# A change to a kernel

A Trainium2 kernel in raw Bass. Each change is traced through the code before it is run; then its result is given, and at the end why.

## The inputs

From the reference program:

~~~python
kernel_name = 'mk_cond_seq_d2_seqx_r4_1e7ce3'
~~~

The reference program's inputs, by name, type and shape:

~~~text
x: float32 [8, 256, 256]
cond_1024: float32 [8, 256]
mask_BxSxSx11_ik0: int32 [8, 256, 256, 11]
L0_cond_W_self: float32 [256, 512]
L0_cond_b_self: float32 [256]
L0_cond_w_bias: float32 [11]
L0_cond_b_bias: float32 []
L0_cond_Wq: float32 [2, 256, 256]
L0_cond_bq: float32 [2, 256]
L0_cond_Wk: float32 [2, 256, 256]
L0_cond_bk: float32 [2, 256]
L0_cond_Wout: float32 [2, 16, 16, 256]
L0_cond_bout: float32 [2, 256]
L1_cond_Wm: float32 [256, 1536]
L1_cond_bm: float32 [1536]
L1_cond_Lam_re: float32 [64]
L1_cond_Lam_im: float32 [64]
L1_cond_B_re: float32 [64, 256]
L1_cond_B_im: float32 [64, 256]
L1_cond_C_re: float32 [256, 64]
L1_cond_C_im: float32 [256, 64]
L1_cond_D_diag: float32 [256]
L1_cond_log_step: float32 [64]
L1_cond_Wc: float32 [256, 512]
L1_cond_bc: float32 [512]
L1_cond_W1: float32 [256, 1024]
L1_cond_b1: float32 [1024]
L1_cond_W2: float32 [1024, 256]
L1_cond_b2: float32 [256]
~~~

## The kernel

This version passes the check below. Parts that the changes do not touch are left out, as marked.

~~~python
from contextlib import ExitStack
import numpy as np
import concourse.bass as bass
from concourse import mybir
F32 = mybir.dt.float32
F32R = mybir.dt.float32r
I32 = mybir.dt.int32
ALU = mybir.AluOpType
ACT = mybir.ActivationFunctionType
AX_X = mybir.AxisListType.X
P = 128
B = 8
N = 256
F = 256
KT = F // P
NT = N // P
D = 2
H = 16
G = F // H
M = 20
# ... lines 21 to 31 stand in the diff
S = 64
FF = 4 * F
FT = FF // P
# ... lines 35 to 41 left out
PI2_H = 6.28125
PI2_M = 1.93500518798828125e-3
# ... lines 44 to 51 stand in the diff
C_ROW = C_SIGN + 1
C_ONE = C_ROW + P
C_BIASROW = C_ONE + GR
# ... lines 55 to 62 stand in the diff
    rep = c[:, C_REP:C_REP + D * HM].reshape(P, D, H, M)
    for d in range(D):
# ... lines 65 to 86 stand in the diff
    c[0, C_ROW + 64] = c[0, C_ROW + 96] = 1
    c[:, C_ONE:C_ONE + GR] = 1
    c[64, C_BIASROW] = c[96, C_BIASROW] = 1
    return c
def build(nc, dram):
    ctx = ExitStack()
    with ctx:
        def sb(name, shape, dt=F32):
            return ctx.enter_context(nc.sbuf_tensor(name, shape, dt))
        def sem(name):
            return ctx.enter_context(nc.semaphore(name))
        def f32(ap):
            return ap.bitcast(F32)
        const = sb("const", [P, C_END])
# ... lines 101 to 107 stand in the diff
        wself, wselfq = (stage[:, 3, k * KT * F:(k + 1) * KT * F].rearrange("p (k n) -> p k n", k=KT)
                         for k in range(2))
        w1 = stage[:, 0:2].rearrange("p a (b n) -> p (a b) n", n=FF)
        w2 = stage[:, 2:4].rearrange("p a (b n) -> p (a b) n", n=F)
        wself_h, wself_l = sb("wself_h", [P, KT, F], F32R), sb("wself_l", [P, KT, F], F32R)
        wq_h, wq_l = sb("wq_h", [P, KT, D * F], F32R), sb("wq_l", [P, KT, D * F], F32R)
        gl_h, gl_l = sb("gl_h", [P, FT, N], F32R), sb("gl_l", [P, FT, N], F32R)
        wk_h, wk_l, wout_h, wout_l = (g[:, k * FT // 2:(k + 1) * FT // 2].rearrange("p (k a) n -> p k (a n)", k=KT)
# ... lines 116 to 118 left out
        NMOD = 8 * KT
# ... lines 120 to 126 left out
        small = sb("small", [P, 2 * D * KT + NMOD + FT + 2 * KT])
        bq, bk, bmod, b12 = (small[:, a:b] for a, b in (
            (0, D * KT), (D * KT, 2 * D * KT), (2 * D * KT, 2 * D * KT + NMOD),
            (2 * D * KT + NMOD, 2 * D * KT + NMOD + FT + 2 * KT)))
        lbias = sb("lbias", [P, L + 1])
        wbias, bbias = lbias[:, 0:L], lbias[:, L:L + 1]
        xkv = sb("xkv", [P, KT, KV])
        xkv_h, xkv_l = sb("xkv_h", [P, KT, KV], F32R), sb("xkv_l", [P, KT, KV], F32R)
# ... lines 135 to 144 stand in the diff
        bri = sb("bri", [P, 2, F])
        bw = sb("bw", [P, 2, F])
# ... lines 147 to 151 left out
        mod = sb("mod", [P, NMOD, B])
# ... lines 153 to 162 left out
        count = sb("count", [P, NT * D * M])
        weighed = sb("weighed", [P, NT * D * M, L])
        vbias = sb("vbias", [P, NT * D * M])
        masked = sb("masked", [P, NT * D * M])
# ... lines 167 to 179 stand in the diff
        cur_g = sb("cur_g", [P, 4])
        st = sb("st", [P, 2, NT, 6])
        mv = sb("mv", [P, 2, NT, 2])
        rstd = sb("rstd", [P, 2, NT])
        veps = sb("veps", [P, 2, NT])
# ... lines 185 to 190 stand in the diff
        bu = sb("bu", [P, 2, N])
        zin = sb("zin", [P, N])
# ... lines 193 to 202 left out
        ps = ctx.enter_context(nc.psum_tensor("ps", [P, 8, 512], F32))
        ROWS, FEAT, SCORE, PROB, B6, B7 = 0, 1, 2, 4, 6, 7
        VO = PROB, B7
# ... lines 206 to 209 left out
        s_const, s_wselfq, s_rows, s_small, s_lam, s_bri, s_cri, s_wmod = (sem(n) for n in (
            "const_loaded", "wselfq_loaded", "rows_loaded", "small_loaded", "lam_loaded", "b_loaded",
            "c_loaded", "wmod_loaded"))
        s_cond, s_const_late = sem("cond_loaded"), sem("const_late_loaded")
        split_order = ("wself", "xkv", "wk", "wq", "wout", "w1", "w2")
        loaded = {n: sem(n + "_loaded") for n in split_order}
        high = sem("high_parts")
        low, low_mlp = sem("low_parts"), sem("low_parts_mlp")
        at = {n: k + 1 for k, n in enumerate(split_order)}
        parts = {"wself": (wself, wself_h, wself_l), "xkv": (xkv, xkv_h, xkv_l), "wk": (wk, wk_h, wk_l),
                 "wq": (wq, wq_h, wq_l), "wout": (wout, wout_h, wout_l), "w1": (w1, w1_h, w1_l),
                 "w2": (w2, w2_h, w2_l)}
        cleared, consts_r, cond_ready, qw_ready, kv_sums, nzkv_ready = (sem(n) for n in (
# ... lines 223 to 230 stand in the diff
        tables_step, weights_step = sem("tables_step"), sem("weights_step")
        gelu_table = sem("gelu_table_loaded")
        turn_parts, b_scales = sem("turn_parts_ready"), sem("b_scales_ready")
        s_xT, s_x, s_adj, s_out = (sem(n) for n in ("xT_loaded", "x_loaded", "adj_loaded", "out_stored"))
        x_high, x_low = sem("x_high"), sem("x_low")
        row_sums, nz_ready, feat_ready, feat_h, feat_l = (sem(n) for n in (
            "row_sums", "nz_ready", "feat_ready", "feat_h_ready", "feat_l_ready"))
        q_ready, q_copied = sem("q_ready"), sem("q_copied")
# ... lines 239 to 245 stand in the diff
            "pt_ready", "pt_copied", "attended", "y_ready"))
        cur_a_s, cur_f_s, cur_g_s = sem("cur_a_ready"), sem("cur_f_ready"), sem("cur_g_ready")
        stats_s, mv_s, veps_s, rstd_s, mrs_s, ln_s, lnt_ready = ([sem(f"{n}_{k}") for k in range(2)] for n in (
            "stats_ready", "mean_var_ready", "var_eps_ready", "rstd_ready", "mean_rstd_ready", "ln_ready",
            "lnt_ready"))
        u_ready, gdu_ready, bu_ready, bu_turned, zin_s, z_s, cz_s, c_ready, a_ready, at_ready = (sem(n) for n in (
            "u_ready", "gdu_ready", "bu_ready", "bu_turned", "scan_input", "scanned", "z_turned",
            "c_ready", "a_ready", "at_ready"))
        y2_ready, y2_copied, m_ready, m_hs, m_ls, h_ready, gelu_s, gl_hs, gl_ls = (sem(n) for n in (
            "y2_ready", "y2_copied", "m_ready", "m_h_ready", "m_l_ready", "h_ready", "gelu_done", "gelu_h_ready",
            "gelu_l_ready"))
        ff_ready, ff_copied, fft_ready, res_ready = (sem(n) for n in (
# ... lines 258 to 260 left out
        def waited(eng, signal, value):
            if not (isinstance(value, int) and value <= 0):
                eng.wait_ge(signal, value)
        def stepper(eng, chain):
            count = {}
            def step(ins, signal=chain):
                count[signal.name] = count.get(signal.name, 0) + 1
                ins.then_inc(signal, 1)
# ... lines 269 to 275 stand in the diff
            turn_c(B - 1)
        @block.sync
        def _(sp):
            def load_xT(u):
                waited(sp, x_low, u)
                sp.dma_start(xT[:], dram["xT"][bass.ds(u, 1)].rearrange("b p k n -> (b p) k n")).then_inc(s_xT, 16)
            def load_adj(u):
                waited(sp, counted, u)
                waited(sp, label_floats, u)
                sp.dma_start(adj[:], dram["adj"][bass.ds(u, 1)].rearrange("b p t l -> (b p) t l")).then_inc(s_adj, 16)
# ... lines 286 to 291 stand in the diff
                    .then_inc(s_out, 16)
            for signal, count in ((ff_copied, KT), (ff_ready, KT), (res_ready, 1), (s_out, 16)):
                sp.sem_inc(signal, GIVEN * count)
            sp.dma_start(lam[:], dram["lam"]).then_inc(s_lam, 16)
            sp.dma_start(wself[:], dram["wself"]).then_inc(loaded["wself"], 16)
            sp.dma_start(xkv[:], dram["xkv"]).then_inc(loaded["xkv"], 16)
            load_xT(0)
            sp.dma_start(const[:, 0:C_LATE], dram["const"][:, 0:C_LATE]).then_inc(s_const, 16)
            sp.dma_start(wk[:], dram["wk"]).then_inc(loaded["wk"], 16)
            load_adj(0)
            sp.dma_start(wq[:], dram["wq"]).then_inc(loaded["wq"], 16)
            sp.dma_start(wout[:], dram["wout"]).then_inc(loaded["wout"], 16)
# ... lines 304 to 325 stand in the diff
            sp.wait_ge(s_out, 16 * (GIVEN + B))
        @block.gpsimd
        def _(pool):
# ... lines 329 to 343 left out
            def x_parts(u):
                pool.wait_ge(x_high, u + 1)
                pool.tensor_tensor(x_l[:], xT[:], f32(x_h[:]), ALU.subtract).then_inc(x_low, 1)
            def label_weights(u):
# ... lines 348 to 366 stand in the diff
                                   ALU.mult).then_inc(probs_ready, 1)
            def rstd_of(u, k):
# ... lines 369 to 374 left out
            def take_s5_params(u):
                waited(pool, a_ready, KT * u)
                pool.tensor_copy(cur_a[:], par_a[:, bass.ds(u, 1), :].rearrange("p b k -> p (b k)"))\
                    .then_inc(cur_a_s, 1)
            def take_mlp_params(u):
                waited(pool, m_ready, KT * u)
# ... lines 381 to 386 left out
            def skip_term(u):
                pool.wait_ge(u_ready, KT * u + KT)
                pool.tensor_tensor(gdu[:], uT[:], cur_a[:, 6:6 + KT].unsqueeze(2).broadcast_to([P, KT, N]), ALU.mult)\
                    .then_inc(gdu_ready, 1)
            def turn(un, ua, ub, uc):
                take_s5_params(ub)
# ... lines 393 to 399 stand in the diff
                probabilities(ua, 0)
                probabilities(ua, 1)
                rstd_of(ub, 1)
                if un is not None:
# ... lines 404 to 413 left out
            step(pool.memset(addn[:], 0.0), cleared)
# ... lines 415 to 420 stand in the diff
            exp_steps(dt, ls, 10)
# ... lines 422 to 425 left out
            step(pool.tensor_scalar(n, n, ROUND, None, ALU.subtract))
            for part in (PI2_H, PI2_M, PI2_L):
                step(pool.tensor_scalar(w, n, part, None, ALU.mult))
                step(pool.tensor_tensor(th, th, w, ALU.subtract))
            step(pool.tensor_scalar(r, th, 1.0 / TWO_PI, None, ALU.mult))
            step(pool.tensor_scalar(fh, r, 4096.0, ROUND, ALU.mult, ALU.add))
            step(pool.tensor_scalar(fh, fh, ROUND, 1.0 / 4096, ALU.subtract, ALU.mult))
# ... lines 433 to 441 stand in the diff
            value_blocks(0)
# ... lines 443 to 447 left out
            step(pool.tensor_scalar(nr, nr, 1.0, None, ALU.subtract))
# ... lines 449 to 457 left out
            step(pool.tensor_tensor(ki, ki, e, ALU.subtract))
# ... lines 459 to 462 left out
            step(pool.tensor_tensor(kis, ki, sign, ALU.mult))
# ... lines 464 to 470 stand in the diff
            skip_term(0)
            pool.wait_ge(high, at["w2"])
            pool.tensor_tensor(w2_l[:], w2[:], f32(w2_h[:]), ALU.subtract).then_inc(low_mlp, 1)
# ... lines 474 to 481 left out
        def _(act):
# ... lines 483 to 486 left out
            def label_float(u):
                act.wait_ge(s_adj, 16 * u + 16)
                waited(act, label_sums, u)
                act.activation(weighed[:], adj[:], ACT.Copy).then_inc(label_floats, 1)
            def features_high(u):
                act.wait_ge(feat_ready, u + 1)
                act.activation(sf_h[:], bank(FEAT, KT, N), ACT.Copy).then_inc(feat_h, 1)
            def queries(u, d):
                act.wait_ge(q_ready, D * u + d + 1)
                for k in range(KT):
                    act.activation(qT[:, d, k], bank(ROWS + d, KT, N)[:, k], ACT.Identity,
                                   bias=bq[:, d * KT + k:d * KT + k + 1]).then_inc(q_copied, 1)
            def additive(u):
                act.wait_ge(addt_ready, u + 1)
                act.activation(addT[:], bank(PROB + 1, NT, P), ACT.Copy).then_inc(addt_copied, 1)
            def exponentials(u, t):
                act.wait_ge(shifted_s, NT * u + t + 1)
# ... lines 504 to 510 stand in the diff
                for k in range(KT):
                    act.activation(uT[:, k], bank(B6, KT, N)[:, k], ACT.Identity, bias=cur_a[:, 2 + k:3 + k],
                                   scale=cur_a[:, k:k + 1]).then_inc(u_ready, 1)
            def mlp_input(u):
                act.wait_ge(lnt_ready[1], u + 1)
                act.wait_ge(cur_f_s, u + 1)
                waited(act, m_ls, KT * u)
                for k in range(KT):
                    act.activation(mt[:, k], bank(B6, KT, N)[:, k], ACT.Identity, bias=cur_f[:, 2 + k:3 + k],
                                   scale=cur_f[:, k:k + 1]).then_inc(m_ready, 1)
            def load_gelu_table(u):
                waited(act, gelu_table, u)
                act.activation(table_use[:], const[:, 0:1], ACT.Gelu_apprx_tanh).then_inc(gelu_table, 1)
            def gelus(u, q):
                if q == 0:
                    act.wait_ge(ff_ready, KT * (GIVEN + u))
                act.wait_ge(h_ready, FT // 2 * u + q + 1)
                for k in (2 * q, 2 * q + 1):
                    act.activation(gl[:, k], bank((PROB, B7)[q % 2], 2, N)[:, k % 2], ACT.Gelu_apprx_tanh,
                                   bias=b12[:, k:k + 1]).then_inc(gelu_s, 1)
                act.wait_ge(gelu_s, FT * u + 2 * q + 2)
                act.activation(gl_h[:, 2 * q:2 * q + 2], gl[:, 2 * q:2 * q + 2], ACT.Copy).then_inc(gl_hs, 1)
            def mlp_output(u):
                act.wait_ge(cur_g_s, u + 1)
                for k in range(KT):
# ... lines 536 to 544 stand in the diff
                act.activation(y2_kept[:], y2[:], ACT.Copy).then_inc(y2_copied, 1)
# ... lines 546 to 584 left out
            act.dma_start(wselfq[:], dram["wselfq"]).then_inc(s_wselfq, 16)
            act.dma_start(condT[:], dram["condT"]).then_inc(s_cond, 16)
            act.dma_start(rows[:], dram["rows"]).then_inc(s_rows, 16)
            act.dma_start(small[:], dram["small"]).then_inc(s_small, 16)
            act.dma_start(lbias[:], dram["lbias"].broadcast_to([P, L + 1])).then_inc(s_small, 16)
# ... lines 590 to 593 left out
            act.dma_start(bri[:], dram["b_ri"]).then_inc(s_bri, 16)
            act.dma_start(cri[:], dram["c_ri"]).then_inc(s_cri, 16)
            act.wait_ge(skv_ready, 1)
            act.activation(skv_h[:], bank(SCORE, KT, KV), ACT.Copy).then_inc(skv_hs, 1)
            high_part("wq")
# ... lines 599 to 609 stand in the diff
            additive(0)
            exponentials(0, 0)
# ... lines 612 to 648 stand in the diff
        @block.tensor
        def _(pe):
            def three(out, wh, wl, xh, xl, first, last):
                pe.matmul(out, wh, xh, start=first, stop=False, skip_group_check=True)
                pe.matmul(out, wh, xl, start=False, stop=False, skip_group_check=True)
                return pe.matmul(out, wl, xh, start=False, stop=last, skip_group_check=True)
            def rowsums(u):
                pe.wait_ge(x_high, u + 1)
                pe.wait_ge(x_low, u + 1)
                waited(pe, q_copied, D * KT * u)
                for k in range(KT):
                    for part in (x_h, x_l):
                        last = pe.matmul(bank(ROWS, N), ones_r[:], part[:, k], start=k == 0 and part is x_h,
# ... lines 662 to 670 left out
            def condition_part(u):
                pe.wait_ge(nz_ready, u + 1)
                for f in range(KT):
                    last = pe.matmul(bank(FEAT, KT, N)[:, f], qw[:, f * P:(f + 1) * P], nz[:], start=False,
                                     stop=f == KT - 1, skip_group_check=True)
                last.then_inc(feat_ready, 1)
            def queries(u, d):
# ... lines 678 to 680 left out
                for f in range(KT):
                    cols = slice(d * F + f * P, d * F + (f + 1) * P)
                    for k in range(KT):
                        last = three(bank(ROWS + d, KT, N)[:, f], wq_h[:, k, cols], wq_l[:, k, cols],
                                     sf_h[:, k], sf_l[:, k], k == 0, k == KT - 1)
                last.then_inc(q_ready, 1)
            def additive(u):
                pe.wait_ge(add_ready, 2 * u + 2)
                waited(pe, pt_copied, NT * u)
                for t in range(NT):
                    last = pe.transpose(bank(PROB + 1, NT, P)[:, t], addn[:, t].rearrange("p d m -> p (d m)"), ident)
# ... lines 692 to 698 stand in the diff
                for d in range(D):
                    out = ps[:, (SCORE, ROWS)[t] + d, 0:HM]
# ... lines 701 to 707 stand in the diff
                pe.wait_ge(probs_ready, NT * u + t + 1)
# ... lines 709 to 719 stand in the diff
                for t in range(NT):
                    rows_t = slice(t * P, (t + 1) * P)
                    for k in range(KT):
                        out = ps[:, FEAT, t * F + k * P:t * F + (k + 1) * P]
                        pe.matmul(out, sf_h[:, k, rows_t], ident_r[:], start=t == 0 and k == 0, stop=False,
                                  skip_group_check=True)
                        pe.matmul(out, sf_l[:, k, rows_t], ident_r[:], start=False, stop=False,
                                  skip_group_check=True)
            def attend(u, t):
# ... lines 729 to 739 stand in the diff
                if n == 0:
                    waited(pe, m_ready, KT * u)
                for t in range(NT):
                    pe.wait_ge(ln_s[n], NT * u + t + 1)
                    for k in range(KT):
                        last = pe.transpose(bank(B6, KT, N)[:, k, t * P:(t + 1) * P],
                                            ln[:, n, t, k * P:(k + 1) * P], ident)
                last.then_inc(lnt_ready[n], 1)
            def s5_in(u):
                pe.wait_ge(u_ready, KT * u + KT)
                for s in range(2):
                    for k in range(KT):
                        last = pe.matmul(bank(B6, 2, N)[:, s], bwT[:, k, s], uT[:, k], start=k == 0,
                                         stop=k == KT - 1)
                last.then_inc(bu_ready, 1)
            def s5_out(u):
                pe.wait_ge(cz_s, u + 1)
                for f in range(KT):
                    for s in range(2):
                        last = pe.matmul(bank(B6, KT, N)[:, f], cw[:, s, f * P:(f + 1) * P], cz[:, s],
                                         start=s == 0, stop=s == 1)
                last.then_inc(c_ready, 1)
            def s5_transposes(u):
                pe.wait_ge(a_ready, KT * (u + 1))
                for t in range(NT):
                    for k in range(KT):
                        last = pe.transpose(bank(B6, NT, F)[:, t, k * P:(k + 1) * P],
                                            aT[:, k, t * P:(t + 1) * P], ident)
                last.then_inc(at_ready, 1)
            def mlp_up(u, q):
# ... lines 770 to 776 left out
                for j in range(2):
                    cols = slice((2 * q + j) * P, (2 * q + j + 1) * P)
                    for k in range(KT):
                        last = three(bank((PROB, B7)[q % 2], 2, N)[:, j], w1_h[:, k, cols],
                                     w1_l[:, k, cols], m_h[:, k], m_l[:, k], k == 0, k == KT - 1)
                last.then_inc(h_ready, 1)
            def mlp_down(u, q, ua):
                if q == 0 and ua is not None:
                    pe.wait_ge(shifted_s, NT * ua + 1)
                pe.wait_ge(gl_hs, FT // 2 * u + q + 1)
                pe.wait_ge(gl_ls, FT // 2 * u + q + 1)
                for f in range(KT):
                    cols = slice(f * P, (f + 1) * P)
                    for k in (2 * q, 2 * q + 1):
                        last = three(ps[:, SCORE + f, 0:N], w2_h[:, k, cols], w2_l[:, k, cols], gl_h[:, k],
                                     gl_l[:, k], k == 0, k == FT - 1)
                    if q == FT // 2 - 1:
                        last.then_inc(ff_ready, 1)
            def mlp_transposes(u):
                for k in range(KT):
                    pe.wait_ge(ff_copied, KT * (GIVEN + u) + k + 1)
                    for t in range(NT):
# ... lines 799 to 814 stand in the diff
                mlp_up(uc, 0)
# ... lines 816 to 900 left out
            for d in range(D):
                for f in range(KT):
                    cols = slice(d * F + f * P, d * F + (f + 1) * P)
                    for k in range(KT):
                        last = three(bank(SCORE + 1 + d, KT, KV)[:, f], wk_h[:, k, cols], wk_l[:, k, cols],
# ... lines 906 to 915 left out
            pe.wait_ge(consts_r, 2)
            scores(0, 0)
            scores(0, 1)
            pe.wait_ge(high, at["wout"])
            pe.wait_ge(low, at["wout"])
            pe.wait_ge(kh_copied, D * KT)
            for g in range(B // GB):
                out, keys = ps[0:GR, VO[g], :], slice(g * GR, (g + 1) * GR)
                for k in range(KT):
                    three(out, skv_h[:, k, keys], skv_l[:, k, keys], wout_h[:, k], wout_l[:, k], k == 0, False)
# ... lines 926 to 950 stand in the diff
            for k in range(KT):
                for s in range(2):
                    last = pe.transpose(ps[:, PROB, (2 * k + s) * P:(2 * k + s + 1) * P], bw[:, s, k * P:(k + 1) * P],
                                        ident)
            last.then_inc(bwt_ready, 1)
# ... lines 956 to 978 stand in the diff
            all_turns(pe, turn, turn_bc, turn_c)
        @block.vector
        def _(dve):
            def nonzero(u):
                dve.wait_ge(row_sums, u + 1)
                dve.tensor_scalar(nz[0:64], ps[0:64, ROWS, 0:N], 0.0, const[0:64, bass.ds(u + C_BSEL, 1)],
                                  ALU.not_equal, ALU.mult).then_inc(nz_ready, 1)
            def features_low(u):
                dve.wait_ge(feat_h, u + 1)
                dve.tensor_tensor(sf_l[:], bank(FEAT, KT, N), f32(sf_h[:]), ALU.subtract).then_inc(feat_l, 1)
# ... lines 989 to 1007 left out
            def shift(u, t):
                dve.wait_ge(scored, NT * u + t + 1)
                first = (SCORE, ROWS)[t]
# ... lines 1011 to 1158 left out
            dve.tensor_tensor(skv_l[:], bank(SCORE, KT, KV), f32(skv_h[:]), ALU.subtract).then_inc(skv_ls, 1)
            low_part("wq")
            features_low(0)
            dve.tensor_copy(ident_r[:], ident).then_inc(consts_r, 1)
            label_counts(0)
            dve.wait_ge(s_const_late, 16)
            dve.tensor_copy(rep_r[:].rearrange("p d k -> p (d k)"), const[:, C_REP:C_REP + D * HM])\
                .then_inc(consts_r, 1)
# ... lines 1167 to 1181 stand in the diff
            time = const[:, C_TIME:C_TIME + N]
            T = lambda k: tb[k]
            step(dve.tensor_scalar(T(0), time, fh, None, ALU.mult))
            step(dve.tensor_scalar(T(1), T(0), ROUND, ROUND, ALU.add, ALU.subtract))
            step(dve.tensor_tensor(T(0), T(0), T(1), ALU.subtract))
# ... lines 1187 to 1210 left out
            step(dve.tensor_tensor(pa[3], gate_a, per_feature(FT + KT), ALU.mult))
            dve.wait_ge(x_high, 2)
            dve.tensor_tensor(x_l[:], xT[:], f32(x_h[:]), ALU.subtract).then_inc(x_low, 1)
            residual(0)
            statistics(0, 0)
            aggregate(0, 0, lambda: None)
# ... lines 1217 to 1222 stand in the diff
            dve.wait_ge(s_bri, 16)
            weight_step(dve.tensor_scalar(bt[:, 0], bri[:, 0], kr, None, ALU.mult))
# ... lines 1225 to 1257 left out
def kernel(x, cond_1024, mask_BxSxSx11_ik0, L0_cond_W_self, L0_cond_b_self, L0_cond_w_bias, L0_cond_b_bias,
# ... lines 1259 to 1280 left out
    arrays = {
# ... lines 1282 to 1298 left out
        "w1": on_rows(L1_cond_W1),
        "w2": on_rows(L1_cond_W2),
        "small": columns(L0_cond_bq, L0_cond_bk, L1_cond_bm, L1_cond_bc, L1_cond_b1, L1_cond_b2, L1_cond_D_diag),
    }
    nc = bacc.Bacc("TRN2", target_bir_lowering=False, num_devices=1, dynamic_dma_scratch_size=1024)
    arrays = {f"in_{n}": np.ascontiguousarray(a) for n, a in arrays.items()}
# ... lines 1305 to 1309 stand in the diff
~~~

## The check

Each version is built for the chip and then run in the instruction-level simulator with its race detector on. The run must end, and the outputs must be finite and agree with the reference within bounds. A version can fail by a data race, a semaphore race, a deadlock, NaN or inf, wrong values, a read of memory that it has not written, or a refusal by the build. The simulator fills memory that was never written with NaN and refuses most reads of bytes that still belong to an earlier tile. The race detector takes semaphore waits and drains, with what follows from them, as order. Queue order serves between TensorE's matmuls and transposes, except in the row-tile case below; on another engine it does not order a compute instruction's write after an earlier compute instruction's read, whatever the distance. It also counts as data races, when nothing orders them, two engines on one PSUM bank and 32-partition quadrant, reads included; two matmuls from different row tiles of one tiling mode into one bank and quadrant; and two Pool instructions in which different Q7 cores both read or both write the same 16 partitions, the cores being counted from each operand's start partition. A wait on an engine's compute instruction covers its earlier compute instructions. Most reads of SBUF or PSUM bytes last written under another tensor's name are refused, padding included.

## Change 1, to the kernel above

~~~diff
--- before.py
+++ after.py
@@ -21,11 +21,11 @@
 L = 11
 HM = H * M
 HB = P // G
-CH = 6
-CR = CH * M
-CHUNK_HEAD = (0, 6, 10)
-CHUNK_COLS = ((0, 96), (96, 192), (192, 256))
-NC = len(CHUNK_HEAD)
+NC = D * HM // P
+CHUNK_COLS = ((0, 112), (96, 208), None, (48, 160), (144, 256))
+CHUNK_AT = (0, 112, 224, 352, 464, 576)
+COPIES = 8
+EDGE = F // 4
 KV = B * M
 GB = 4
 GR = GB * M
@@ -44,8 +44,7 @@
 PI2_L = 3.0199159819567e-7
 SIN_SCALE = 6.2831845
 C_ID = 0
-C_KMASK = C_ID + P
-C_BSEL = C_KMASK + HB
+C_BSEL = C_ID + P
 C_KVSEL = C_BSEL + B
 C_TIME = C_KVSEL + KV
 C_SIGN = C_TIME + N
@@ -55,8 +54,18 @@
 C_LATE = C_BIASROW + 1
 C_REP = C_LATE
 C_VMASK = C_REP + D * HM
-C_GSEL = C_VMASK + F
-C_END = C_GSEL + GB * CR
+C_END = C_VMASK + CHUNK_AT[NC]
+def value_runs():
+    runs = []
+    for c in range(NC):
+        m, d = c * P % M, c * P // HM
+        if CHUNK_COLS[c] is None:
+            runs.append((m, F - EDGE, CHUNK_AT[c] + EDGE, EDGE))
+            runs.append((m, F, CHUNK_AT[c], EDGE))
+        else:
+            lo, hi = CHUNK_COLS[c]
+            runs.append((m, d * F + lo, CHUNK_AT[c], hi - lo))
+    return runs
 def constants():
     c = np.zeros((P, C_END), np.float32)
     c[:, C_ID:C_ID + P] = np.eye(P)
@@ -65,22 +74,18 @@
         for m in range(M):
             rep[64 * d + m, d, :, m] = 1
             rep[64 * d + M + m, d, :, m] = 1
-    for n, (lo, hi) in enumerate(CHUNK_COLS):
-        for r in range(CR):
-            h = CHUNK_HEAD[n] + r // M
-            a, b = max(lo, h * G), min(hi, (h + 1) * G)
-            if a < b:
-                c[r, C_VMASK + a:C_VMASK + b] = 1
-    for p in range(P):
-        c[p, C_KMASK + p // G] = 0.25
+    for n in range(NC):
+        for r in range(P):
+            d, h = divmod((n * P + r) // M, H)
+            if CHUNK_COLS[n] is None:
+                a = (h * G - (F - EDGE) + EDGE, h * G)[d]
+            else:
+                a = h * G - CHUNK_COLS[n][0]
+            c[r, C_VMASK + CHUNK_AT[n] + a:C_VMASK + CHUNK_AT[n] + a + G] = 1
     for b in range(B):
         for r in (b, 32 + b):
             c[r, C_BSEL + b] = 1
             c[r, C_KVSEL + b * M:C_KVSEL + (b + 1) * M] = 1
-    gsel = c[:, C_GSEL:C_GSEL + GB * CR].reshape(P, GB, CH, M)
-    for b in range(GB):
-        for m in range(M):
-            gsel[b * M + m, b, :, m] = 1
     c[:, C_TIME:C_TIME + N] = np.arange(N)
     c[:S, C_SIGN] = -1
     c[S:, C_SIGN] = 1
@@ -101,7 +106,6 @@
         ident = const[:, C_ID:C_ID + P]
         ident_r = sb("ident_r", [P, P], F32R)
         rep_r = sb("rep_r", [P, D, HM], F32R)
-        gsel_r = sb("gsel_r", [P, GB, CR], F32R)
         ones_r = sb("ones_r", [P, P], F32R)
         stage = sb("stage", [P, 4, KT * D * F])
         wk, wq, wout = (stage[:, k].rearrange("p (k n) -> p k n", k=KT) for k in range(3))
@@ -135,10 +139,9 @@
         nzkv = sb("nzkv", [P, KV], F32R)
         qw = sb("qw", [P, F], F32R)
         skv_h, skv_l = sb("skv_h", [P, KT, KV], F32R), sb("skv_l", [P, KT, KV], F32R)
+        bk4 = sb("bk4", [P, D * KT])
         kh = sb("kh", [P, D * KT, KV])
-        vo_h, vo_l = (gl_h[:, k * FT // 2:(k + 1) * FT // 2].rearrange("p (g a) n -> p g (a n)", g=B // GB)
-                      for k in range(2))
-        vo_all = sb("vo_all", [P, B, D * F])
+        vo_rows = sb("vo_rows", [P, B, CHUNK_AT[NC]])
         lam = sb("lam", [P, 3])
         sc = sb("sc", [P, 40])
         sci = sb("sci", [P, 1], I32)
@@ -167,13 +170,13 @@
         addv = sb("addv", [P, NT, D, M])
         addn = sb("addn", [P, NT, D, 64])
         addT = sb("addT", [P, NT, P], F32R)
-        kbd = sb("kbd", [P, D * KT, HB, M])
-        vbd = sb("vbd", [P, D, F])
+        kbd = sb("kbd", [P, 2, D, KT, HB, M])
+        vbd = sb("vbd", [P, CHUNK_AT[NC]])
         smax = sb("smax", [P, NT, D * H])
         soft = sb("soft", [P, NT, D * H, M])
         ssum = sb("ssum", [P, NT, D * H])
         srec = sb("srec", [P, NT, D * H])
-        pT = sb("pT", [P, NT, D, NC * P])
+        pT = sb("pT", [P, NT, NC * P])
         y = sb("y", [P, NT, F])
         cur_a = sb("cur_a", [P, 8])
         cur_f = sb("cur_f", [P, 4])
@@ -185,6 +188,7 @@
         half, eps = sb("half", [P, NT]), sb("eps", [P, NT])
         mrs = sb("mrs", [P, 2, NT])
         ln = sb("ln", [P, 2, NT, F])
+        vo = ln[0:GR, :].rearrange("p n t f -> p n (t f)")
         y2_kept = sb("y2_kept", [P, NT, F])
         uT = sb("uT", [P, KT, N])
         gdu = sb("gdu", [P, KT, N])
@@ -223,8 +227,9 @@
             "cleared", "consts_rounded", "cond_part_ready", "qw_ready", "kv_sums", "nzkv_ready"))
         skv_ready, skv_hs, skv_ls, kh_ready, kh_copied = (sem(n) for n in (
             "skv_ready", "skv_h_ready", "skv_l_ready", "kh_ready", "kh_copied"))
-        vo_ready, vo_hs, vo_ls, vo_spread, vo_copied = (sem(n) for n in (
-            "vo_ready", "vo_h_ready", "vo_l_ready", "vo_spread", "vo_copied"))
+        vo_ready, vo_copied, vo_stored, vo_first, vo_rest = (sem(n) for n in (
+            "vo_ready", "vo_copied", "vo_stored", "vo_rows_first", "vo_rows_rest"))
+        kbd_cleared, bk4_ready = sem("kbd_cleared"), sem("bk4_ready")
         mod_ready, mod_copied, params_step = sem("mod_ready"), sem("mod_copied"), sem("params_ready")
         s5_step, turns, rot_ready, bw_ready, cw_ready, bwt_ready, bwt_copied = (sem(n) for n in (
             "s5_step", "turns_ready", "rot_ready", "bw_ready", "cw_ready", "bwt_ready", "bwt_copied"))
@@ -239,7 +244,7 @@
         label_floats = sem("label_floats")
         counted, label_weighed, label_sums, label_add, add_ready, addt_ready, addt_copied = (sem(n) for n in (
             "counted", "label_weighed", "label_sums", "label_add", "add_ready", "addt_ready", "addt_copied"))
-        kbd_ready, vbd_ready = sem("kbd_ready"), sem("vbd_ready")
+        kbd_ready, vbd_ready = [sem(f"kbd_ready_{k}") for k in range(2)], sem("vbd_ready")
         scored, maxed, shifted_s, exped, summed, inverted, probs_ready = (sem(n) for n in (
             "scored", "maxed", "shifted_ready", "exped", "summed", "inverted", "probs_ready"))
         pt_ready, pt_copied, attended, y_ready = (sem(n) for n in (
@@ -269,7 +274,7 @@
                 eng.wait_ge(signal, count[signal.name])
             return step
         def all_turns(eng, turn, turn_bc, turn_c):
-            with eng.Fori(0, B - 3) as i:
+            for i in range(B - 3):
                 turn(i + 3, i + 2, i + 1, i)
             turn(None, B - 1, B - 2, B - 3)
             turn_bc(B - 1, B - 2)
@@ -286,6 +291,22 @@
             def load_x(u):
                 waited(sp, y_ready, u)
                 sp.dma_start(x[:], dram["x"][bass.ds(u, 1)].rearrange("b (t p) f -> p (b t) f", p=P)).then_inc(s_x, 16)
+            def key_blocks(u):
+                if u >= 2:
+                    sp.wait_ge(scored, NT * (u - 1))
+                for h in range(HB):
+                    rows_h = slice(h * G, (h + 1) * G)
+                    sp.dma_start(kbd[rows_h, u % 2, :, :, h, :],
+                                 kh[rows_h, :, u * M:(u + 1) * M].rearrange("p (d k) m -> p d k m", d=D))                        .then_inc(kbd_ready[u % 2], 16)
+            def value_rows(first, last, signal):
+                values = dram["vo"].rearrange("b c m f -> (c m) b f")
+                for m, col, at, wide in value_runs():
+                    sp.dma_start(vo_rows[:, first:last, at:at + wide],
+                                 values[m:m + P, first:last, col:col + wide]).then_inc(signal, 16)
+            def copies_of_values(b):
+                g, k = divmod(b, GB)
+                sp.dma_start(dram["vo"][b].rearrange("c m f -> m c f"),
+                             vo[k * M:(k + 1) * M, g].unsqueeze(1).broadcast_to([M, COPIES, D * F])).then_inc(vo_stored, 16)
             def store(u):
                 sp.wait_ge(res_ready, GIVEN + u + 1)
                 sp.dma_start(dram["out"][bass.ds(u, 1)].rearrange("b (t p) f -> p (b t) f", p=P), res[:])\
@@ -304,22 +325,37 @@
             sp.dma_start(const[:, C_LATE:C_END], dram["const"][:, C_LATE:C_END]).then_inc(s_const_late, 16)
             sp.dma_start(late[:], dram["wmod"]).then_inc(s_wmod, 16)
             load_x(0)
-            for name, before in (("w1", "wq"), ("w2", "wout")):
-                sp.wait_ge(low, at[before])
-                if name == "w2":
-                    sp.wait_ge(cond_ready, 1)
-                sp.dma_start(parts[name][0][:], dram[name]).then_inc(loaded[name], 16)
+            sp.wait_ge(low, at["wq"])
+            sp.dma_start(w1[:], dram["w1"]).then_inc(loaded["w1"], 16)
+            sp.wait_ge(kbd_cleared, 1)
+            sp.wait_ge(kh_copied, D * KT)
+            key_blocks(0)
+            sp.wait_ge(vo_copied, 1)
+            copies_of_values(0)
+            sp.wait_ge(vo_stored, 16)
+            value_rows(0, 1, vo_first)
+            sp.wait_ge(low, at["wout"])
+            sp.wait_ge(cond_ready, 1)
+            sp.dma_start(w2[:], dram["w2"]).then_inc(loaded["w2"], 16)
             load_xT(1)
             load_adj(1)
+            sp.wait_ge(vo_copied, B // GB)
+            for b in range(1, B):
+                copies_of_values(b)
+            sp.wait_ge(vo_stored, 16 * B)
+            value_rows(1, B, vo_rest)
             for u in (1, 2):
+                key_blocks(u)
                 load_xT(u + 1)
                 load_adj(u + 1)
                 load_x(u)
-            with sp.Fori(0, B - 4) as i:
+            for i in range(B - 4):
+                key_blocks(i + 3)
                 load_xT(i + 4)
                 load_adj(i + 4)
                 load_x(i + 3)
                 store(i)
+            key_blocks(B - 1)
             load_x(B - 1)
             for u in range(B - 4, B):
                 store(u)
@@ -348,19 +384,11 @@
                 pool.wait_ge(label_floats, u + 1)
                 pool.tensor_tensor(weighed[:], weighed[:], wbias[:].unsqueeze(1).broadcast_to([P, NT * D * M, L]),
                                    ALU.mult).then_inc(label_weighed, 1)
-            def key_blocks(u):
-                waited(pool, scored, NT * u)
-                keys = kh[:, :, bass.ds(u * M, M)]
-                pool.tensor_tensor(kbd[:], keys.unsqueeze(2).broadcast_to([P, D * KT, HB, M]),
-                                   const[:, C_KMASK:C_KMASK + HB].unsqueeze(1).unsqueeze(3)
-                                   .broadcast_to([P, D * KT, HB, M]), ALU.mult).then_inc(kbd_ready, 1)
             def value_blocks(u):
                 waited(pool, attended, u)
-                pool.wait_ge(vo_copied, u + 1)
-                pool.tensor_tensor(vbd[0:CR, :, :], vo_all[0:CR, bass.ds(u, 1), :]
-                                   .rearrange("p b (d f) -> p (b d) f", d=D),
-                                   const[0:CR, C_VMASK:C_VMASK + F].unsqueeze(1).broadcast_to([CR, D, F]),
-                                   ALU.mult).then_inc(vbd_ready, 1)
+                if u <= 1:
+                    pool.wait_ge((vo_first, vo_rest)[u], 16 * len(value_runs()))
+                pool.tensor_tensor(vbd[:], vo_rows[:, u], const[:, C_VMASK:C_END], ALU.mult).then_inc(vbd_ready, 1)
             def probabilities(u, t):
                 pool.wait_ge(inverted, NT * u + t + 1)
                 pool.tensor_tensor(soft[:, t], soft[:, t], srec[:, t].unsqueeze(2).broadcast_to([P, D * H, M]),
@@ -393,7 +421,6 @@
                 take_mlp_params(ub)
                 take_gate(uc)
                 label_weights(ua)
-                key_blocks(ua)
                 rstd_of(ub, 0)
                 skip_term(ub)
                 value_blocks(ua)
@@ -415,6 +442,7 @@
             step(pool.memset(half[:], -0.5), cleared)
             step(pool.memset(eps[:], EPS), cleared)
             step(pool.memset(f32(ones_r[:]), 1.0), cleared)
+            pool.memset(kbd[:], 0.0).then_inc(kbd_cleared, 1)
             lr, li, ls = lam[:, 0:1], lam[:, 1:2], lam[:, 2:3]
             dt, a, th, n, r, w = v(0), v(1), v(2), v(3), v(4), v(5)
             pool.wait_ge(s_lam, 16)
@@ -433,9 +461,6 @@
             step(pool.tensor_tensor(fl, r, fh, ALU.subtract), turn_parts)
             pool.wait_ge(s_small, 16 * 2)
             label_weights(0)
-            pool.wait_ge(kh_copied, D * KT)
-            pool.wait_ge(s_const, 16)
-            key_blocks(0)
             probabilities(0, 0)
             probabilities(0, 1)
             pool.wait_ge(s_const_late, 16)
@@ -464,7 +489,6 @@
             step(pool.tensor_tensor(krs, kr, sign, ALU.mult))
             step(pool.tensor_scalar(krs, krs, -1.0, None, ALU.mult), b_scales)
             rstd_of(0, 0)
-            key_blocks(1)
             value_blocks(1)
             pool.wait_ge(params_step, 4)
             take_s5_params(0)
@@ -504,7 +528,8 @@
                 act.activation(soft[:, t], soft[:, t], ACT.Exp).then_inc(exped, 1)
             def transposed(u, t):
                 act.wait_ge(pt_ready, NT * u + t + 1)
-                act.activation(pT[0:CR, t], ps[0:CR, PROB:PROB + D, 0:NC * P], ACT.Copy).then_inc(pt_copied, 1)
+                act.activation(pT[:, t], ps[:, PROB:PROB + 2].rearrange("p b n -> p (b n)")[:, 0:NC * P], ACT.Copy)\
+                    .then_inc(pt_copied, 1)
             def s5_input(u):
                 act.wait_ge(lnt_ready[0], u + 1)
                 act.wait_ge(cur_a_s, u + 1)
@@ -536,9 +561,6 @@
                     act.wait_ge(ff_ready, KT * (GIVEN + u) + k + 1)
                     act.activation(ffT[:, k], ps[:, SCORE + k, 0:N], ACT.Identity, bias=cur_g[:, 2 + k:3 + k],
                                    scale=cur_g[:, k:k + 1]).then_inc(ff_copied, 1)
-            def copy_values(b):
-                act.wait_ge(vo_spread, b + 1)
-                act.activation(vo_all[0:CR, b], ps[0:CR, B7, :], ACT.Copy).then_inc(vo_copied, 1)
             def keep_y2(u):
                 act.wait_ge(y2_ready, u + 1)
                 act.wait_ge(res_ready, GIVEN + u)
@@ -599,11 +621,13 @@
             label_float(0)
             features_high(0)
             act.wait_ge(s_small, 16 * 2)
+            act.activation(bk4[:], bk, ACT.Copy, scale=0.25).then_inc(bk4_ready, 1)
+            act.wait_ge(bk4_ready, 1)
             for d in range(D):
                 act.wait_ge(kh_ready, d + 1)
                 for k in range(KT):
                     act.activation(kh[:, d * KT + k], bank(SCORE + 1 + d, KT, KV)[:, k], ACT.Identity,
-                                   bias=bk[:, d * KT + k:d * KT + k + 1]).then_inc(kh_copied, 1)
+                                   bias=bk4[:, d * KT + k:d * KT + k + 1], scale=0.25).then_inc(kh_copied, 1)
             high_part("wout")
             queries(0, 0)
             queries(0, 1)
@@ -612,37 +636,29 @@
             exponentials(0, 1)
             for g in range(B // GB):
                 act.wait_ge(vo_ready, g + 1)
-                act.activation(vo_h[0:GR, g], ps[0:GR, VO[g], :], ACT.Copy).then_inc(vo_hs, 1)
+                act.activation(vo[:, g], ps[0:GR, VO[g], :], ACT.Copy).then_inc(vo_copied, 1)
             transposed(0, 0)
-            copy_values(0)
             tokens_high(1)
             label_float(1)
             transposed(0, 1)
             act.wait_ge(turns, 2)
             for k in range(2):
                 act.activation(rot[:, k], tb[4 + k], ACT.Sin, scale=SIN_SCALE).then_inc(rot_ready, 1)
-            copy_values(1)
             features_high(1)
             high_part("w1")
-            copy_values(2)
             queries(1, 0)
             queries(1, 1)
             additive(1)
             high_part("w2")
-            copy_values(3)
             s5_input(0)
             act.wait_ge(bwt_ready, 1)
             act.activation(bwT[:].rearrange("p k s q -> p (k s q)"), ps[:, PROB, :], ACT.Copy).then_inc(bwt_copied, 1)
             exponentials(1, 0)
-            copy_values(4)
             exponentials(1, 1)
-            copy_values(5)
             label_float(2)
             tokens_high(2)
             transposed(1, 0)
-            copy_values(6)
             transposed(1, 1)
-            copy_values(7)
             mlp_input(0)
             load_gelu_table(0)
             all_turns(act, turn, turn_bc, turn_c)
@@ -692,7 +708,7 @@
                 last.then_inc(addt_ready, 1)
             def scores(u, t):
                 if t == 0:
-                    pe.wait_ge(kbd_ready, u + 1)
+                    pe.wait_ge(kbd_ready[u % 2], 16 * HB * (u // 2 + 1))
                     pe.wait_ge(q_copied, D * KT * (u + 1))
                     pe.wait_ge(addt_copied, u + 1)
                 rows_t = slice(t * P, (t + 1) * P)
@@ -701,7 +717,7 @@
                     pe.matmul(out, addT[:, t], rep_r[:, d], start=True, stop=False, skip_group_check=True)
                     for k in range(KT):
                         last = pe.matmul(out[:, k * HB * M:(k + 1) * HB * M], qT[:, d, k, rows_t],
-                                         kbd[:, d * KT + k].rearrange("p h m -> p (h m)"), start=False,
+                                         kbd[:, u % 2, d, k].rearrange("p h m -> p (h m)"), start=False,
                                          stop=k == KT - 1, skip_group_check=True)
                 last.then_inc(scored, 1)
             def prob_transposes(u, t):
@@ -709,11 +725,9 @@
                 waited(pe, pt_copied, NT * u + t)
                 if t == 0:
                     waited(pe, gelu_s, FT * (u - 1) - 2)
-                for d in range(D):
-                    rows_of = soft[:, t, d * H:(d + 1) * H].rearrange("p h m -> p (h m)")
-                    for c, h in enumerate(CHUNK_HEAD):
-                        last = pe.transpose(ps[0:CR, PROB + d, c * P:(c + 1) * P],
-                                            rows_of[:, h * M:h * M + CR], ident)
+                for c in range(NC):
+                    last = pe.transpose(ps[:, PROB + c // 4, c % 4 * P:(c % 4 + 1) * P],
+                                        soft[:, t].rearrange("p h m -> p (h m)")[:, c * P:(c + 1) * P], ident)
                 last.then_inc(pt_ready, 1)
             def own_features(u):
                 pe.wait_ge(shifted_s, NT * u + NT)
@@ -729,11 +743,15 @@
                 if t == 0:
                     pe.wait_ge(vbd_ready, u + 1)
                 pe.wait_ge(pt_copied, NT * u + t + 1)
-                for d in range(D):
-                    for c, (lo, hi) in enumerate(CHUNK_COLS):
-                        last = pe.matmul(ps[:, FEAT, t * F + lo:t * F + hi], pT[0:CR, t, d, c * P:(c + 1) * P],
-                                         vbd[0:CR, d, lo:hi], start=False,
-                                         stop=t == NT - 1 and d == D - 1 and c == NC - 1, skip_group_check=True)
+                for c in range(NC):
+                    out, values = ps[:, FEAT, t * F:(t + 1) * F], vbd[:, CHUNK_AT[c]:CHUNK_AT[c + 1]]
+                    if CHUNK_COLS[c] is None:
+                        out = out.rearrange("p (a e) -> p a e", e=EDGE)[:, 0:F // EDGE:F // EDGE - 1]
+                        values = values.rearrange("p (a e) -> p a e", e=EDGE)
+                    else:
+                        out = out[:, CHUNK_COLS[c][0]:CHUNK_COLS[c][1]]
+                    last = pe.matmul(out, pT[:, t, c * P:(c + 1) * P], values, start=False,
+                                     stop=t == NT - 1 and c == NC - 1, skip_group_check=True)
                 if t == NT - 1:
                     last.then_inc(attended, 1)
             def ln_transposes(u, n):
@@ -799,16 +817,6 @@
                         last = pe.transpose(bank(B7, NT, F)[:, t, k * P:(k + 1) * P],
                                             ffT[:, k, t * P:(t + 1) * P], ident)
                 last.then_inc(fft_ready, 1)
-            def spread(b):
-                if b == 0:
-                    pe.wait_ge(consts_r, 3)
-                    pe.wait_ge(vo_hs, B // GB)
-                    pe.wait_ge(vo_ls, B // GB)
-                waited(pe, vo_copied, b)
-                out = ps[0:CR, B7, :]
-                pe.matmul(out, gsel_r[0:GR, b % GB], vo_h[0:GR, b // GB], start=True, stop=False)
-                pe.matmul(out, gsel_r[0:GR, b % GB], vo_l[0:GR, b // GB], start=False, stop=True)\
-                    .then_inc(vo_spread, 1)
             def turn(un, ua, ub, uc):
                 rowsums(ua)
                 features(ua)
@@ -926,25 +934,20 @@
                 pe.matmul(out, const[0:1, C_ONE:C_ONE + GR], rows[:, F:F + D * F], start=False, stop=True,
                           skip_group_check=True).then_inc(vo_ready, 1)
             own_features(0)
-            pe.wait_ge(vo_hs, 1)
-            pe.wait_ge(vo_ls, 1)
+            pe.wait_ge(vo_copied, 1)
             prob_transposes(0, 0)
-            spread(0)
             modulations(range(2, NMOD // 2))
             prob_transposes(0, 1)
             attend(0, 0)
             attend(0, 1)
-            spread(1)
             rowsums(1)
             features(1)
             condition_part(1)
-            spread(2)
             queries(1, 0)
             queries(1, 1)
             additive(1)
             pe.wait_ge(mod_copied, 1)
             ln_transposes(0, 0)
-            spread(3)
             scores(1, 0)
             pe.wait_ge(bw_ready, 2)
             pe.wait_ge(pt_copied, NT)
@@ -956,23 +959,19 @@
             scores(1, 1)
             pe.wait_ge(bwt_copied, 1)
             s5_in(0)
-            spread(4)
             pe.wait_ge(shifted_s, NT + 1)
             modulations(range(NMOD // 2, NMOD - 3))
             pe.wait_ge(cw_ready, 2)
             s5_out(0)
-            spread(5)
             own_features(1)
             prob_transposes(1, 0)
             s5_transposes(0)
             modulations(range(NMOD - 3, NMOD))
-            spread(6)
             prob_transposes(1, 1)
             attend(1, 0)
-            spread(7)
             ln_transposes(0, 1)
             attend(1, 1)
-            pe.wait_ge(vo_copied, B)
+            pe.wait_ge(vo_copied, B // GB)
             pe.wait_ge(mod_copied, 2)
             pe.wait_ge(high, at["w2"])
             pe.wait_ge(low_mlp, 2)
@@ -1167,15 +1166,10 @@
             dve.wait_ge(s_small, 16 * 2)
             label_biases(0)
             low_part("wout")
-            dve.tensor_copy(gsel_r[:].rearrange("p b k -> p (b k)"), const[:, C_GSEL:C_GSEL + GB * CR])\
-                .then_inc(consts_r, 1)
             shift(0, 0)
             shift(0, 1)
             for g in range(B // GB):
                 sums(0, g)
-                dve.wait_ge(vo_hs, g + 1)
-                dve.tensor_tensor(vo_l[0:GR, g], ps[0:GR, VO[g], :], f32(vo_h[0:GR, g]), ALU.subtract)\
-                    .then_inc(vo_ls, 1)
             label_counts(1)
             step = stepper(dve, tables_step)
             dve.wait_ge(turn_parts, 1)
@@ -1217,6 +1211,7 @@
             nonzero(1)
             features_low(1)
             label_biases(1)
+            dve.wait_ge(vo_stored, 16 * B)
             normalize(0, 0)
             weight_step = stepper(dve, weights_step)
             dve.wait_ge(b_scales, 1)
@@ -1305,5 +1300,6 @@
     dram = {n[3:]: nc.dram_tensor(n, a.shape, mybir.dt.from_np(a.dtype), kind="ExternalInput").ap()
             for n, a in arrays.items()}
     dram["out"] = nc.dram_tensor("out", (B, N, F), F32, kind="ExternalOutput").ap()
+    dram["vo"] = nc.dram_tensor("vo", (B, COPIES, M, D * F), F32, kind="Internal").ap()
     build(nc, dram)
     return run_bass_kernel_spmd(nc, [arrays], core_ids=[0]).results[0]["out"]
~~~

### Trace

1. Hunks in order.
- Constants: `NC = D * HM // P` = 5, `CHUNK_COLS`, `CHUNK_AT`, `COPIES`, `EDGE` = 64. C_KMASK and C_GSEL go; C_VMASK is 576 wide.
- `value_runs` and new masks.
- Buffers: gsel_r, vo_h/vo_l and vo_all go; bk4, vo_rows and a `vo` view of ln arrive. kbd doubles; vbd and pT are reshaped.
- Semaphores: vo_stored, vo_first, vo_rest, kbd_cleared, bk4_ready; kbd_ready becomes a pair.
- all_turns and SP's loop are unrolled. SP gains key_blocks, copies_of_values and value_rows.
- Pool loses key_blocks and two waits, gains a kbd memset, and multiplies full-width vbd.
- ACT: bk4, scale 0.25, plain vo copies, `transposed` over all 128 partitions; copy_values goes.
- PE: five transposes, five attend matmuls, no spread.
- DVE: no gsel copy and no vo_l; a wait on vo_stored before normalize(0,0). A DRAM tensor "vo" is added.

2. Chunk geometry. Flat row c*128+r belongs to head (c*128+r)//20. Chunk 0: heads 0–6, columns 0–112. Chunk 1: heads 6–12, 96–208. Chunk 2: flat heads 12–19, meaning d0 heads 12–15 (columns 192–256) and d1 heads 0–3 (0–64). Chunk 3: d1 heads 3–9, 48–160. Chunk 4: d1 heads 9–15, 144–256. All match `CHUNK_COLS`. Widths 112, 112, 128, 112, 112 match CHUNK_AT.

3. Are the halves of the middle chunk swapped? The output view `[:, 0:F // EDGE:F // EDGE - 1]` is 0:4:3, blocks 0 and 3. Values block 0 therefore goes to columns 0–63, block 1 to 192–255. value_runs puts source column 256 (d1, column 0) at `CHUNK_AT[c]`, and 192 (d0) at +64. The mask has a = h*16-128 for d0, 64 at h=12, and a = h*16 for d1. Consistent. Moving and output are both [128,2,64] within one bank.

4. Row phase: m = c*128 % 20 = 0, 8, 16, 4, 12. DRAM rows (c m) number 160; the highest slice ends at 144. Row r gives slot (m+r)%20, as the flat index requires. d = c*P//HM is 0, 0, (None), 1, 1. Six runs cover 0–576 without a hole, so vbd reads no NaN.

5. Counts: vo_first and vo_rest each receive six DMAs, and Pool waits 96. vo_stored: b=0 is waited at 16 before b=1..7 are issued, then 128. The Trainium skill's DMA page warns that a partial count of overlapping DMAs on one semaphore proves nothing; every wait here is the full total of what has been issued. SP waits vo_stored before reading the DRAM back.

6. `vo` aliases ln. Shape: ln[0:80] is [80,2,2,256], viewed as [80,2,512]; the copy source is ps[0:80, bank, 512]. Could normalize overwrite it before the stores read it? `dve.wait_ge(vo_stored, 16 * B)` stands before normalize(0,0). ACT's write is ordered through vo_copied, SP and vo_stored. The name stays ln.

7. Key blocks. kbd is memset whole by Pool, and SP waits kbd_cleared and kh_copied 4. Eight DMAs per unit fill partitions 16h..16h+15, head slot h, giving 128 on kbd_ready[u%2]. PE waits 128*(u//2+1): u=0 128 on sem 0, u=1 128 on sem 1, u=2 256, u=7 512. Reuse: key_blocks(2) waits scored 2, (7) waits 12 (unit 5 finished). PE had waited the former count, so increments of two units do not mix. Scale: 0.25*(x+b) = 0.25x + bk4, and powers of two are exact. bk4 is written after s_small and waited before its read.

8. PSUM: transposes go to PROB columns 0–511 and PROB+1 columns 0–127. `transposed` reads 640 contiguous columns, all written. The previous contents, vo group 0 in PROB, are released by `pe.wait_ge(vo_copied, 1)`, and addT in PROB+1 by addt_copied. Vo group 1 in B7 is read by ACT at vo_copied 2. PE's next printed B7 writes are mlp ones after `pe.wait_ge(vo_copied, B // GB)`. The modulations body is left out; the former spreads overwrote all of B7 between modulations and before mod_copied 2, so its sums are not kept there.

9. Removed waits. Pool loses `s_const`, yet reads sign (C_SIGN, in the early part). That read follows value_blocks(0), whose vo_first depends on SP, ACT's vo copy, and PE work that came after ident was read. probabilities(0,0) also follows the DVE chain. So const is ordered, the engines that read ident having needed it themselves. PE loses the per-b vo_copied waits: scores, prob_transposes and attend have their own waits (kbd_ready, q_copied, probs_ready, pt_copied), and attend(1,1) waits pt_copied 4 before mlp_up reuses PROB. ACT loses vo_spread: tokens_high(1) follows transposed(0,0), whose pt_ready comes after PE's features(0). consts_r now tops out at the 2 that scores wait for; the wait for 3 left with spread.

10. Deadlock in the prologue. SP: low wq, w1, kbd_cleared, kh_copied, key_blocks(0), vo_copied 1. The last needs scores(0), DVE shifts, ACT exponentials and PE's vo matmuls, which need wout, loaded earlier, and kh_copied, for which SP has already waited. Then value_rows(0), w2, xT(1), adj(1), vo_copied 2, the stores. DVE's label_counts(1) needs adj(1); it is issued with nothing waiting on that count. vo_stored 128 does not need anything after normalize(0,0). Pool's value_blocks(0) gets vo_first before attend(0). No cycle.

11. i=0: key_blocks(3) waits scored 4, placed after load_x(2) (y_ready 2, produced in the prologue); scores(3) belongs to the second turn. i=3: key_blocks(6) sits after store(2), used in the fifth turn. key_blocks(7) follows store(3) and serves the turn (None,7,6,5). Each is issued at least a turn ahead. With unrolled integers, `if u <= 1` and u % 2 are plain Python; the tail called the same bodies with integers.

12. Space. const -672, gsel_r -1920, vo_all to vo_rows +2048, kbd +2560, vbd +256, pT -1024, bk4 +16: about +1264 bytes. Several allocations are left out, so no total can be formed. Three net semaphores are added.

13. Weighing. The riskiest new access is the vo view over ln, closed by `dve.wait_ge(vo_stored, 16 * B)`; next is kbd reuse, closed by `sp.wait_ge(scored, NT * (u - 1))`. No fault was found in values, order or shapes. What remains is the small SBUF growth and omitted lines. The forecast is a pass.

Verdict before the run: it passes the check (chance of passing: 82 in 100).

### Result

The version passed the check.

## Why change 1 passed

A near version failed with a semaphore race:

~~~text
SemaphoreRace: PE (I-1429) waits for semaphore $174 kbd_ready >= 256, which can be met by SP (I-112) (incremented it to 144), SP (I-113) (incremented it to 160), SP (I-114) (incremented it to 176), SP (I-115) (incremented it to 192), SP (I-116) (incremented it to 208), SP (I-117) (incremented it to 224), SP (I-118) (incremented it to 240), SP (I-119) (incremented it to 256) and also by SP (I-128) (incremented it to 272), SP (I-129) (incremented it to 288), SP (I-130) (incremented it to 304), SP (I-131) (incremented it to 320), SP (I-132) (incremented it to 336), SP (I-133) (incremented it to 352), SP (I-134) (incremented it to 368), SP (I-135) (incremented it to 384): on hardware the wait ma [cut]
~~~

From that version to this one:

~~~diff
--- before.py
+++ after.py
@@ -245,5 +245,5 @@
         counted, label_weighed, label_sums, label_add, add_ready, addt_ready, addt_copied = (sem(n) for n in (
             "counted", "label_weighed", "label_sums", "label_add", "add_ready", "addt_ready", "addt_copied"))
-        kbd_ready, vbd_ready = sem("kbd_ready"), sem("vbd_ready")
+        kbd_ready, vbd_ready = [sem(f"kbd_ready_{k}") for k in range(2)], sem("vbd_ready")
         scored, maxed, shifted_s, exped, summed, inverted, probs_ready = (sem(n) for n in (
             "scored", "maxed", "shifted_ready", "exped", "summed", "inverted", "probs_ready"))
@@ -298,5 +298,5 @@
                     rows_h = slice(h * G, (h + 1) * G)
                     sp.dma_start(kbd[rows_h, u % 2, :, :, h, :],
-                                 kh[rows_h, :, u * M:(u + 1) * M].rearrange("p (d k) m -> p d k m", d=D))                        .then_inc(kbd_ready, 16)
+                                 kh[rows_h, :, u * M:(u + 1) * M].rearrange("p (d k) m -> p d k m", d=D))                        .then_inc(kbd_ready[u % 2], 16)
             def value_rows(first, last, signal):
                 values = dram["vo"].rearrange("b c m f -> (c m) b f")
@@ -709,5 +709,5 @@
             def scores(u, t):
                 if t == 0:
-                    pe.wait_ge(kbd_ready, 16 * HB * (u + 1))
+                    pe.wait_ge(kbd_ready[u % 2], 16 * HB * (u // 2 + 1))
                     pe.wait_ge(q_copied, D * KT * (u + 1))
                     pe.wait_ge(addt_copied, u + 1)
~~~

The riskiest place is the doubled `kbd`: SP runs one unit ahead. The only wait inside `key_blocks(2)` is `sp.wait_ge(scored, NT * (u - 1))`, which is scored 2, meaning unit 0. PE may still be standing at its wait for unit 1.

In the near version all units incremented one `kbd_ready`. Unit 1's eight DMAs raise it to 256, and unit 2's raise it from 272 to 384. The message names PE's wait for 256, SP I-112 to I-119 (the visible values run from 144 to 256) and SP I-128 to I-135. The skill's DMA page gives the same ground for DMAs in flight on one semaphore: later completions can fill an earlier count.

Here `.then_inc(kbd_ready[u % 2], 16)` and `pe.wait_ge(kbd_ready[u % 2], 16 * HB * (u // 2 + 1))` split the counts. Unit 2 increments semaphore 0 only after scored 2, so PE has already passed its wait for 128 there. Unit 3 increments semaphore 1 only after scored 4, after PE passed unit 1's wait. Unit 7 waits 512 after scored 12. No two units' increments are in flight on one semaphore.

The `vo` view over `ln` is held by `dve.wait_ge(vo_stored, 16 * B)`.

On a chip. No chip run of this version is shown, and a pass in the simulator leaves that open.

The trace in hindsight. Step 7 decided it: it counted each parity's semaphore against the scored wait, exactly the near version's fault.
False: step 1, Pool loses "key_blocks and two waits"; outside key_blocks, `kh_copied`, `s_const` and the per-unit `vo_copied` wait go, three.
False: step 8, "the former spreads overwrote all of B7"; they wrote `ps[0:CR, B7, :]`, 120 of 128 partitions.
False: step 10, "nothing waiting on that count"; `waited(sp, counted, u)` in `load_adj(2)` waits counted 2.
Step 8 on modulations and step 11 on y_ready rest on left-out lines. The pass settles the space, the deadlock and the bank doubts for the checker.

To carry over. When DMAs fill a double buffer one unit ahead of the consumer, check whether the next unit's increments are ordered after the consumer's wait on the same semaphore, or after the increments which that wait counts. One semaphore per slot, with the refill gated on that slot's last use, keeps each count unambiguous.
